# Start-up rework of the fp32r split matmul: one native piece, whole-piece loads, uniform two-block normalisation units

A Trainium2 kernel in raw Bass, reviewed for correctness before it was run.

## The reference

~~~python
import numpy as np
import jax
import jax.numpy as jnp
def _softmax(x, axis=-1):
    return jax.nn.softmax(x, axis=axis)
def _gelu(x):
    return jax.nn.gelu(x, approximate=True)
def _silu(x):
    return jax.nn.silu(x)
def _sigmoid(x):
    return jax.nn.sigmoid(x)
def _layernorm(x, axis=-1, eps=1e-05):
    m = jnp.mean(x, axis=axis, keepdims=True)
    v = jnp.var(x, axis=axis, keepdims=True)
    return (x - m) / jnp.sqrt(v + eps)
def _scatter_add(tgt, idx, src, axis=0):
    return tgt.at[idx].add(src)
def _segment_sum(src, seg, n):
    return jax.ops.segment_sum(src, seg, n)
kernel_name = 'mk_adj_preln_d1_adj_r2_30725a'
def setup_inputs(seed: int=0):
    np.random.seed(seed)
    _w = jnp.asarray
    def _rec_inputs():
        import jax
        import jax.numpy as jnp
        _gk = jax.random.key(seed)
        x = -0.0005207 + 1.001 * jax.random.normal(jax.random.fold_in(_gk, 1), (8192, 128), jnp.float32)
        _a = jax.random.bernoulli(jax.random.fold_in(_gk, 2), 0.00195312, (8192, 8192))
        _a = jnp.logical_or(_a, jnp.swapaxes(_a, -1, -2))
        _a = jnp.logical_or(_a, jnp.eye(8192, dtype=bool))
        _af = _a.astype(jnp.float32)
        _af = _af * jax.random.uniform(jax.random.fold_in(_gk, 3), (8192, 8192), jnp.float32, 0.05, 1)
        adj = _af
        return (x, adj)
    x, adj = _rec_inputs()
    def _L0_gnn_setup():
        import jax, jax.numpy as jnp
        import numpy as np
        ALPHA = 0.1
        N, F = (8192, 128)
        key = jax.random.key(seed)
        k1, k2, k3 = jax.random.split(key, 3)
        x = jax.random.normal(k1, (N, F), dtype=jnp.float32)
        adj = jax.random.uniform(k2, (N, N), dtype=jnp.float32)
        h = jax.random.normal(k3, (N, F), dtype=jnp.float32)
        return {'x': x, 'adj': adj, 'h': h}
    _L0_gnn_all = _L0_gnn_setup()
    _L0_gnn_in = {k: v for k, v in _L0_gnn_all.items() if k in ('h',)}
    del _L0_gnn_all
    return {'x': x, 'adj': adj, 'L0_gnn_h': _L0_gnn_in['h']}
def reference(x, adj, L0_gnn_h):
    import jax
    import jax.numpy as jnp
    def _L0_gnn_ref(x, adj, h):
        import jax, jax.numpy as jnp
        import numpy as np
        ALPHA = 0.1
        N, F = (8192, 128)
        return (1.0 - ALPHA) * (adj @ x) + ALPHA * h
    h = jnp.maximum(_layernorm(x, axis=-1), 0.0)
    x = x + _L0_gnn_ref(h, adj, L0_gnn_h)
    return x
_drawn_inputs = setup_inputs
def setup_inputs(seed=0):
    import zlib
    import numpy as np
    out = dict(_drawn_inputs(seed))
    spreads = {}
    factors = {'L0_gnn_h': 3.787}
    for name, (base, spread) in spreads.items():
        noise = np.random.default_rng([zlib.crc32(name.encode()), seed]).standard_normal(out[name].shape)
        drawn = base * np.exp(spread * noise) if base else spread * noise
        out[name] = jnp.asarray(drawn.astype(out[name].dtype))
    for name, factor in factors.items():
        out[name] = (out[name] * factor).astype(out[name].dtype)
    return out
~~~

## The kernel before

This version passed the check below.

~~~python
from contextlib import ExitStack
import concourse.bass as bass
from concourse import mybir
N, F = 8192, 128
P = 128
BLOCKS = N // P
SEG = 512
CHUNKS = N // SEG
QUAD = 4
PIECE = QUAD * SEG
ALPHA = 0.1
EPS = 1e-5
WIDE = 8
QUADS = WIDE // QUAD
WIDE_PIECES = BLOCKS * QUADS
TALL_PIECES = BLOCKS // QUAD
PIECES = WIDE_PIECES + (CHUNKS - WIDE) * TALL_PIECES
NATIVE_BLOCKS = 1
NATIVE = NATIVE_BLOCKS * QUADS
MIXED, MIXED_FROM = NATIVE - 1, QUAD // 2
RAW_SLOTS, SPLIT_SLOTS = 6, 3
EARLY, EARLY_LOW = 2, 40
PARTS = {_q: 2 for _q in range(EARLY)}
LOW_PARTS = {_q: 2 for _q in range(EARLY_LOW)}
PART = PIECE // 2
FINE = range(NATIVE, EARLY_LOW)
FINE_LOW = range(NATIVE, 10)
BY_SCALAR = [(0, 1), (1, 1)]
FIRST, UNIT = 4, 2
UNITS = [(0, FIRST)] + [(_b, _b + UNIT) for _b in range(FIRST, BLOCKS, UNIT)]
GROUPS = [(0, 1), (1, FIRST)] + UNITS[1:]
X_RING, H_RING = 24, 16
LATE = 20
LOAD_X_AT = {}
STATS_AT, AGGREGATE_AT, SHIFT_AT = {}, {}, {}
SCALE_AT, HIGH_H_AT = {}, {}
for _u in range(1, len(UNITS)):
    _a = UNITS[_u][0]
    _due = QUADS * _a
    if _a < LATE:
        LOAD_X_AT[_due - 5] = _u
        STATS_AT[_due - 6] = [_a, _a + 1]
        AGGREGATE_AT[_due - 4] = SHIFT_AT[_due - 3] = _u + 1
    else:
        LOAD_X_AT[_due - 6] = _u
        STATS_AT[_due - 6], STATS_AT[_due - 5] = [_a], [_a + 1]
        AGGREGATE_AT[_due - 5] = SHIFT_AT[_due - 4] = _u + 1
    SCALE_AT[_due - 2] = HIGH_H_AT[_due - 1] = _u
FINISH = [(0, WIDE_PIECES), (1, WIDE_PIECES + 3)]
for _j in range(1, CHUNKS - WIDE):
    FINISH.append((WIDE + _j - 1, WIDE_PIECES + TALL_PIECES * _j + 1))
    if _j + 1 < WIDE:
        FINISH.append((_j + 1, WIDE_PIECES + TALL_PIECES * _j + 8))
FINISH.append((CHUNKS - 1, PIECES))
FINISH_AT = {at: n for n, (_, at) in enumerate(FINISH)}
TURN_OF = {c: n for n, (c, _) in enumerate(FINISH)}
RES_RING = 8
RES_LOAD_AT, RES_SUM_AT = {}, {}
for _n, (_, _at) in enumerate(FINISH):
    RES_LOAD_AT[44 + 10 * _n if _n < RES_RING else _at - 9] = _n
    RES_SUM_AT[45 + 10 * _n if _n < RES_RING else _at - 8] = _n
WARM_UP = 22
def parts(q):
    n = PARTS.get(q, 1)
    width = PIECE // n
    return [(i, slice(i * width, (i + 1) * width)) for i in range(n)]
def ends(q, halves):
    if q == MIXED:
        return list(range(MIXED_FROM + 1, QUAD + 1))
    if q in FINE and halves is PARTS or q in FINE_LOW:
        return [1, 2, 3, 4]
    return [2, 4] if q in halves else [4]
def steps(q, halves):
    begin = MIXED_FROM if q == MIXED else 0
    for end in ends(q, halves):
        yield begin * PARTS.get(q, 1) // QUAD, slice(begin * SEG, end * SEG)
        begin = end
def steps_through(q, halves, seg=QUAD - 1):
    own = next(i for i, end in enumerate(ends(q, halves)) if seg < end) + 1
    return sum(len(ends(k, halves)) for k in range(MIXED, q)) + own
def part_of(q, seg):
    return seg * PARTS.get(q, 1) // QUAD
def unit_of(k):
    return 0 if k < FIRST else 1 + (k - FIRST) // UNIT
def pieces_of_chunk(c):
    if c < WIDE:
        return WIDE_PIECES - QUADS + c // QUAD + 1
    return WIDE_PIECES + (c - WIDE + 1) * TALL_PIECES
def build(nc, x, adj_early, adj_wide, adj_tall, res, out):
    fp32, fp32r, bf16 = mybir.dt.float32, mybir.dt.float32r, mybir.dt.bfloat16
    ALU = mybir.AluOpType
    ACT = mybir.ActivationFunctionType
    ctx = ExitStack()
    with ctx:
        def sb(name, shape, dt=fp32):
            return ctx.enter_context(nc.sbuf_tensor(name, shape, dt))
        def sem(name):
            return ctx.enter_context(nc.semaphore(name))
        h_hi = sb("h_hi", [P, BLOCKS, F], fp32r)
        h_lo = sb("h_lo", [P, BLOCKS, F], fp32r)
        raw = sb("raw", [P, RAW_SLOTS, PIECE])
        a_hi = sb("a_hi", [P, SPLIT_SLOTS, PIECE], fp32r)
        a_lo = sb("a_lo", [P, SPLIT_SLOTS, PIECE], fp32r)
        x_sb = sb("x_sb", [P, X_RING, F])
        h_full = sb("h_full", [P, H_RING, F])
        res_sb = sb("res_sb", [P, 2, SEG])
        residual = sb("residual", [P, RES_RING, SEG])
        finished = sb("finished", [P, 2, SEG])
        stats = sb("stats", [P, BLOCKS, 6])
        mean_var = sb("mean_var", [P, BLOCKS, 2])
        var_eps = sb("var_eps", [P, BLOCKS])
        exponent = sb("exponent", [P, FIRST])
        rstd = sb("rstd", [P, BLOCKS])
        shift = sb("shift", [P, BLOCKS])
        warm = sb("warm", [P, SEG // 2], bf16)
        acc = ctx.enter_context(nc.psum_tensor("acc", [P, WIDE, SEG], fp32))
        x_landed = [sem(f"x_landed{n}") for n in range(len(UNITS) + 1)]
        part_landed = [[sem(f"part_landed{s}_{i}") for i in range(2)] for s in range(RAW_SLOTS)]
        raw_landed = [sem(f"raw_landed{s}") for s in range(RAW_SLOTS)]
        res_landed = sem("res_landed")
        stored = [sem(f"stored{s}") for s in range(2)]
        warm_ready = sem("warm_ready")
        exponent_ready = sem("exponent_ready")
        stats_ready = sem("stats_ready")
        mean_var_ready = sem("mean_var_ready")
        var_eps_ready = sem("var_eps_ready")
        rstd_ready = sem("rstd_ready")
        positive_ready = sem("positive_ready")
        scale_ready = sem("scale_ready")
        first_h_ready = sem("first_h_ready")
        h_full_ready = sem("h_full_ready")
        h_hi_ready = sem("h_hi_ready")
        h_lo_ready = sem("h_lo_ready")
        hi_ready = sem("hi_ready")
        lo_ready = sem("lo_ready")
        piece_used = sem("piece_used")
        residual_ready = sem("residual_ready")
        finished_ready = sem("finished_ready")
        def landed_turn(q):
            return sum(1 for k in range(q % RAW_SLOTS, q + 1, RAW_SLOTS) if (k in PARTS) == (q in PARTS))
        def wait_landed(engine, q, i):
            if q in PARTS:
                engine.wait_ge(part_landed[q % RAW_SLOTS][i], 16 * landed_turn(q))
            else:
                engine.wait_ge(raw_landed[q % RAW_SLOTS], 16 * landed_turn(q))
        def load_part(engine, q, i, cols):
            n = PARTS[q]
            at = (i % (n // 2)) * (PIECE // n)
            engine.dma_start(raw[:, q % RAW_SLOTS, cols],
                             adj_early[q, i // (n // 2), :, at:at + PIECE // n]
                             ).then_inc(part_landed[q % RAW_SLOTS][i], 16)
        def in_x(k):
            return k % X_RING
        def in_h(k):
            return k % H_RING
        block = ctx.enter_context(nc.Block())
        @block.sync
        def _(sp):
            def load_x(n, a, b):
                if a >= X_RING:
                    sp.wait_ge(h_full_ready, unit_of(b - 1 - X_RING) + 1)
                sp.dma_start(x_sb[:, in_x(a):in_x(a) + b - a, :], x[:, a:b, :]).then_inc(x_landed[n], 16)
            def load_piece(q):
                if q >= RAW_SLOTS + NATIVE:
                    sp.wait_ge(lo_ready, steps_through(q - RAW_SLOTS, LOW_PARTS))
                elif q >= RAW_SLOTS:
                    sp.wait_ge(piece_used, q - RAW_SLOTS + 1)
                if q in PARTS:
                    for i, cols in parts(q):
                        if (q, i) not in BY_SCALAR:
                            load_part(sp, q, i, cols)
                else:
                    source = adj_wide[q - EARLY, :, :] if q < WIDE_PIECES else adj_tall[q - WIDE_PIECES, :, :]
                    sp.dma_start(raw[:, q % RAW_SLOTS, :], source).then_inc(raw_landed[q % RAW_SLOTS], 16)
            def load_residual(n):
                if n:
                    sp.wait_ge(residual_ready, n)
                sp.dma_start(res_sb[:, :, :], res[FINISH[n][0], :, :, :]).then_inc(res_landed, 16)
            def store(n):
                sp.wait_ge(finished_ready, n + 1)
                sp.dma_start(out[FINISH[n][0], :, :], finished[:, n % 2, :]).then_inc(stored[n % 2], 16)
            load_x(0, 0, 1)
            for q in range(PIECES):
                if q in LOAD_X_AT:
                    u = LOAD_X_AT[q]
                    load_x(u + 1, *UNITS[u])
                load_piece(q)
                if q in RES_LOAD_AT:
                    load_residual(RES_LOAD_AT[q])
                if q - RAW_SLOTS - 1 in FINISH_AT:
                    store(FINISH_AT[q - RAW_SLOTS - 1])
            last = len(FINISH) - 1
            sp.wait_ge(finished_ready, last + 1)
            sp.dma_start(out[FINISH[last][0], :, 0:SEG // 2],
                         finished[:, last % 2, 0:SEG // 2]).then_inc(stored[last % 2], 16)
            sp.wait_ge(finished_ready, last + 2)
            sp.dma_start(out[FINISH[last][0], :, SEG // 2:SEG],
                         finished[:, last % 2, SEG // 2:SEG]).then_inc(stored[last % 2], 16)
            sp.wait_ge(stored[(last + 1) % 2], 16 * ((last + 1) // 2))
            sp.wait_ge(stored[last % 2], 16 * (last // 2 + 2))
        @block.gpsimd
        def _(pool):
            nc.gpsimd.memset(warm[:, :], 0.0).then_inc(warm_ready, 1)
            nc.gpsimd.memset(exponent[:, :], -0.5).then_inc(exponent_ready, 1)
            pool.wait_ge(exponent_ready, 1)
            for g, (a, b) in enumerate(GROUPS):
                pool.wait_ge(var_eps_ready, g + 1)
                nc.gpsimd.tensor_tensor(rstd[:, a:b], var_eps[:, a:b], exponent[:, 0:b - a],
                                        ALU.pow).then_inc(rstd_ready, 1)
        @block.scalar
        def _(act):
            def scale_h(blocks):
                for k in blocks:
                    last = nc.scalar.activation(h_full[:, in_h(k), :], x_sb[:, in_x(k), :], ACT.Relu,
                                                bias=shift[:, k:k + 1], scale=rstd[:, k:k + 1])
                return last
            def high_h(u):
                act.wait_ge(h_full_ready, u + 1)
                a, b = UNITS[u]
                nc.scalar.activation(h_hi[:, a:b, :], h_full[:, in_h(a):in_h(a) + b - a, :],
                                     ACT.Copy).then_inc(h_hi_ready, 1)
            def scale_unit(u):
                a, b = UNITS[u]
                act.wait_ge(scale_ready, u + 1)
                if a >= H_RING:
                    act.wait_ge(h_lo_ready, unit_of(b - 1 - H_RING) + 1)
                scale_h(range(a, b)).then_inc(h_full_ready, 1)
            act.dma_start(x_sb[:, 1:FIRST, :], x[:, 1:FIRST, :]).then_inc(x_landed[1], 16)
            for q, i in BY_SCALAR:
                load_part(act, q, i, dict(parts(q))[i])
            act.wait_ge(scale_ready, 1)
            scale_h(range(1, FIRST)).then_inc(h_full_ready, 1)
            act.wait_ge(first_h_ready, 1)
            high_h(0)
            for q in range(MIXED, PIECES):
                for i, cols in steps(q, PARTS):
                    wait_landed(act, q, i)
                    if cols.start == 0 and q >= MIXED + SPLIT_SLOTS:
                        act.wait_ge(piece_used, q - SPLIT_SLOTS + 1)
                    nc.scalar.activation(a_hi[:, q % SPLIT_SLOTS, cols], raw[:, q % RAW_SLOTS, cols],
                                         ACT.Copy).then_inc(hi_ready, 1)
                if q in SCALE_AT:
                    scale_unit(SCALE_AT[q])
                if q in HIGH_H_AT:
                    high_h(HIGH_H_AT[q])
        @block.vector
        def _(dve):
            def statistics(k):
                return nc.vector.bn_stats(stats[:, k, :], x_sb[:, in_x(k), :])
            def wait_x(k):
                if k == UNITS[unit_of(k)][0]:
                    dve.wait_ge(x_landed[unit_of(k) + 1], 16)
            def aggregate(g):
                a, b = GROUPS[g]
                dve.wait_ge(stats_ready, g + 1)
                for k in range(a, b):
                    last = nc.vector.bn_aggr(mean_var[:, k, :], stats[:, k, :])
                last.then_inc(mean_var_ready, 1)
                dve.wait_ge(mean_var_ready, g + 1)
                nc.vector.tensor_scalar(var_eps[:, a:b], mean_var[:, a:b, 1], EPS, None,
                                        ALU.add).then_inc(var_eps_ready, 1)
            def make_shift(g):
                a, b = GROUPS[g]
                dve.wait_ge(rstd_ready, g + 1)
                nc.vector.scalar_tensor_tensor(out=shift[:, a:b], in0=mean_var[:, a:b, 0], scalar=-1.0,
                                               in1=rstd[:, a:b], op0=ALU.mult,
                                               op1=ALU.mult).then_inc(scale_ready, 1)
            def low_h(u):
                a, b = UNITS[u]
                dve.wait_ge(h_hi_ready, u + 1)
                nc.vector.tensor_tensor(h_lo[:, a:b, :], h_full[:, in_h(a):in_h(a) + b - a, :],
                                        h_hi[:, a:b, :].bitcast(fp32), ALU.subtract).then_inc(h_lo_ready, 1)
            def low_a(q):
                for _, cols in steps(q, LOW_PARTS):
                    dve.wait_ge(hi_ready, steps_through(q, PARTS, cols.stop // SEG - 1))
                    if cols.start == 0 and q >= MIXED + SPLIT_SLOTS:
                        dve.wait_ge(piece_used, q - SPLIT_SLOTS + 1)
                    nc.vector.tensor_tensor(a_lo[:, q % SPLIT_SLOTS, cols], raw[:, q % RAW_SLOTS, cols],
                                            a_hi[:, q % SPLIT_SLOTS, cols].bitcast(fp32),
                                            ALU.subtract).then_inc(lo_ready, 1)
            def add_residual(n):
                dve.wait_ge(res_landed, 16 * (n + 1))
                if n >= RES_RING:
                    dve.wait_ge(finished_ready, n - RES_RING + 1)
                nc.vector.scalar_tensor_tensor(out=residual[:, n % RES_RING, :], in0=res_sb[:, 1, :], scalar=ALPHA,
                                               in1=res_sb[:, 0, :], op0=ALU.mult,
                                               op1=ALU.add).then_inc(residual_ready, 1)
            def finish(n, cols):
                c = FINISH[n][0]
                if cols.start == 0:
                    dve.wait_ge(residual_ready, n + 1)
                    dve.wait_ge(piece_used, pieces_of_chunk(c))
                    if n >= 2:
                        dve.wait_ge(stored[n % 2], 16 * (n // 2))
                nc.vector.scalar_tensor_tensor(out=finished[:, n % 2, cols], in0=acc[:, c % WIDE, cols],
                                               scalar=1.0 - ALPHA, in1=residual[:, n % RES_RING, cols],
                                               op0=ALU.mult, op1=ALU.add).then_inc(finished_ready, 1)
            dve.wait_ge(x_landed[0], 16)
            statistics(0).then_inc(stats_ready, 1)
            aggregate(0)
            nc.vector.tensor_scalar(x_sb[:, 0, :], x_sb[:, 0, :], mean_var[:, 0, 0:1], 0.0, ALU.subtract,
                                    ALU.max).then_inc(positive_ready, 1)
            dve.wait_ge(positive_ready, 1)
            dve.wait_ge(rstd_ready, 1)
            nc.vector.tensor_scalar(h_full[:, 0, :], x_sb[:, 0, :], rstd[:, 0:1], None,
                                    ALU.mult).then_inc(first_h_ready, 1)
            dve.wait_ge(x_landed[1], 16)
            for k in range(1, FIRST):
                last = statistics(k)
            last.then_inc(stats_ready, 1)
            aggregate(1)
            make_shift(1)
            low_h(0)
            for q in range(MIXED, PIECES):
                low_a(q)
                for k in STATS_AT.get(q, []):
                    wait_x(k)
                    last = statistics(k)
                    if any(k == end - 1 for _, end in GROUPS):
                        last.then_inc(stats_ready, 1)
                if q in AGGREGATE_AT:
                    aggregate(AGGREGATE_AT[q])
                if q in SHIFT_AT:
                    make_shift(SHIFT_AT[q])
                if q in HIGH_H_AT:
                    low_h(HIGH_H_AT[q])
                if q in FINISH_AT:
                    finish(FINISH_AT[q], slice(0, SEG))
                if q in RES_SUM_AT:
                    add_residual(RES_SUM_AT[q])
            last = len(FINISH) - 1
            finish(last, slice(0, SEG // 2))
            finish(last, slice(SEG // 2, SEG))
        @block.tensor
        def _(pe):
            pe.wait_ge(warm_ready, 1)
            for _ in range(WARM_UP):
                nc.tensor.matmul(acc[:, WIDE - 1, 0:SEG // 2], warm[:, 0:P], warm[:, :], start=True, stop=True)
            pe.wait_ge(first_h_ready, 1)
            for q in range(NATIVE):
                k, quad = q // QUADS, q % QUADS
                for j in range(MIXED_FROM if q == MIXED else QUAD):
                    wait_landed(pe, q, part_of(q, j))
                    last = nc.tensor.matmul(acc[:, quad * QUAD + j, :], h_full[:, k, :],
                                            raw[:, q, j * SEG:(j + 1) * SEG], start=(k == 0), stop=False)
                if q < MIXED:
                    last.then_inc(piece_used, 1)
            k, quad, slot = MIXED // QUADS, MIXED % QUADS, MIXED % SPLIT_SLOTS
            pe.wait_ge(h_hi_ready, unit_of(k) + 1)
            for j in range(MIXED_FROM, QUAD):
                pe.wait_ge(hi_ready, steps_through(MIXED, PARTS, j))
                nc.tensor.matmul(acc[:, quad * QUAD + j, :], h_hi[:, k, :], a_hi[:, slot, j * SEG:(j + 1) * SEG],
                                 start=(k == 0), stop=False)
            pe.wait_ge(h_lo_ready, unit_of(k) + 1)
            for j in range(MIXED_FROM, QUAD):
                nc.tensor.matmul(acc[:, quad * QUAD + j, :], h_lo[:, k, :], a_hi[:, slot, j * SEG:(j + 1) * SEG],
                                 start=False, stop=False)
            for j in range(MIXED_FROM, QUAD):
                pe.wait_ge(lo_ready, steps_through(MIXED, LOW_PARTS, j))
                last = nc.tensor.matmul(acc[:, quad * QUAD + j, :], h_hi[:, k, :],
                                        a_lo[:, slot, j * SEG:(j + 1) * SEG], start=False, stop=False)
            last.then_inc(piece_used, 1)
            for q in range(NATIVE, WIDE_PIECES):
                k, quad, slot = q // QUADS, q % QUADS, q % SPLIT_SLOTS
                fresh = quad == 0 and (k == NATIVE_BLOCKS or k == UNITS[unit_of(k)][0])
                if fresh:
                    pe.wait_ge(h_hi_ready, unit_of(k) + 1)
                bounds = [0] + (ends(q, PARTS) if q in FINE else [2, 4])
                for half in [range(a, b) for a, b in zip(bounds, bounds[1:])]:
                    for j in half:
                        cols = slice(j * SEG, (j + 1) * SEG)
                        pe.wait_ge(hi_ready, steps_through(q, PARTS, j))
                        nc.tensor.matmul(acc[:, quad * QUAD + j, :], h_hi[:, k, :], a_hi[:, slot, cols],
                                         start=False, stop=False)
                    if fresh and half.start == 0:
                        pe.wait_ge(h_lo_ready, unit_of(k) + 1)
                    for j in half:
                        cols = slice(j * SEG, (j + 1) * SEG)
                        nc.tensor.matmul(acc[:, quad * QUAD + j, :], h_lo[:, k, :], a_hi[:, slot, cols],
                                         start=False, stop=False)
                for j in range(QUAD):
                    cols = slice(j * SEG, (j + 1) * SEG)
                    pe.wait_ge(lo_ready, steps_through(q, LOW_PARTS, j))
                    last = nc.tensor.matmul(acc[:, quad * QUAD + j, :], h_hi[:, k, :], a_lo[:, slot, cols],
                                            start=False, stop=(k == BLOCKS - 1))
                last.then_inc(piece_used, 1)
            for q in range(WIDE_PIECES, PIECES):
                c, p = WIDE + (q - WIDE_PIECES) // TALL_PIECES, (q - WIDE_PIECES) % TALL_PIECES
                slot, bank = q % SPLIT_SLOTS, acc[:, c % WIDE, :]
                if p == 0:
                    pe.wait_ge(finished_ready, TURN_OF[c % WIDE] + 1)
                pe.wait_ge(hi_ready, steps_through(q, PARTS))
                for b in range(QUAD):
                    k, cols = p * QUAD + b, slice(b * SEG, (b + 1) * SEG)
                    nc.tensor.matmul(bank, h_hi[:, k, :], a_hi[:, slot, cols], start=(k == 0), stop=False)
                    nc.tensor.matmul(bank, h_lo[:, k, :], a_hi[:, slot, cols], start=False, stop=False)
                pe.wait_ge(lo_ready, steps_through(q, LOW_PARTS))
                for b in range(QUAD):
                    k, cols = p * QUAD + b, slice(b * SEG, (b + 1) * SEG)
                    last = nc.tensor.matmul(bank, h_hi[:, k, :], a_lo[:, slot, cols], start=False,
                                            stop=(k == BLOCKS - 1))
                last.then_inc(piece_used, 1)
def kernel(x, adj, L0_gnn_h):
    import numpy as np
    import concourse.bacc as bacc
    from concourse.bass_utils import run_bass_kernel_spmd
    x, adj, h0 = np.asarray(x), np.asarray(adj), np.asarray(L0_gnn_h)
    wide = WIDE * SEG
    adj_wide = np.ascontiguousarray(
        adj[:wide].reshape(QUADS, QUAD, SEG, BLOCKS, P).transpose(3, 0, 4, 1, 2)
    ).reshape(WIDE_PIECES, P, PIECE)
    adj_early = np.ascontiguousarray(adj_wide[:EARLY].reshape(EARLY, P, 2, PART).transpose(0, 2, 1, 3))
    adj_tall = np.ascontiguousarray(
        adj[wide:].reshape(CHUNKS - WIDE, SEG, TALL_PIECES, QUAD, P).transpose(0, 2, 4, 3, 1)
    ).reshape(PIECES - WIDE_PIECES, P, PIECE)
    x_t = x.reshape(CHUNKS, SEG, F).transpose(0, 2, 1)
    h0_t = h0.reshape(CHUNKS, SEG, F).transpose(0, 2, 1)
    arrays = {
        "x_dram": np.ascontiguousarray(x.reshape(BLOCKS, P, F).transpose(1, 0, 2)),
        "early_dram": adj_early,
        "wide_dram": np.ascontiguousarray(adj_wide[EARLY:]),
        "tall_dram": adj_tall,
        "res_dram": np.ascontiguousarray(np.stack([x_t, h0_t], axis=2)),
    }
    nc = bacc.Bacc("TRN2", target_bir_lowering=False, num_devices=1)
    ins = [nc.dram_tensor(name, a.shape, mybir.dt.from_np(a.dtype), kind="ExternalInput").ap()
           for name, a in arrays.items()]
    out = nc.dram_tensor("out_dram", (CHUNKS, F, SEG), mybir.dt.float32, kind="ExternalOutput").ap()
    build(nc, *ins, out)
    result = run_bass_kernel_spmd(nc, [arrays], core_ids=[0]).results[0]["out_dram"]
    return np.ascontiguousarray(result.reshape(CHUNKS, F, SEG).transpose(0, 2, 1)).reshape(N, F)
~~~

## The change

The kernel computes x + 0.9·(adj @ relu(layernorm(x))) + 0.1·h, with each fp32 operand split into high and low fp32r parts. The change simplifies the opening. Only piece 0 is multiplied natively in fp32, and the piece that was half native and half split is gone. Every adjacency piece arrives as one DMA on one semaphore per raw slot. Normalisation runs in uniform units of two blocks, with the statistics of blocks 2 and 3 taken in the VectorE prologue, so the first split piece can start sooner and the early-load machinery disappears.

~~~diff
--- before.py
+++ after.py
@@ -14,28 +14,23 @@
 QUADS = WIDE // QUAD
 WIDE_PIECES = BLOCKS * QUADS
 TALL_PIECES = BLOCKS // QUAD
 PIECES = WIDE_PIECES + (CHUNKS - WIDE) * TALL_PIECES
-NATIVE_BLOCKS = 1
-NATIVE = NATIVE_BLOCKS * QUADS
-MIXED, MIXED_FROM = NATIVE - 1, QUAD // 2
+NATIVE = 1
 RAW_SLOTS, SPLIT_SLOTS = 6, 3
-EARLY, EARLY_LOW = 2, 40
-PARTS = {_q: 2 for _q in range(EARLY)}
-LOW_PARTS = {_q: 2 for _q in range(EARLY_LOW)}
-PART = PIECE // 2
+EARLY_LOW = 40
 FINE = range(NATIVE, EARLY_LOW)
 FINE_LOW = range(NATIVE, 10)
-BY_SCALAR = [(0, 1), (1, 1)]
-FIRST, UNIT = 4, 2
-UNITS = [(0, FIRST)] + [(_b, _b + UNIT) for _b in range(FIRST, BLOCKS, UNIT)]
-GROUPS = [(0, 1), (1, FIRST)] + UNITS[1:]
+UNIT = 2
+UNITS = [(_b, _b + UNIT) for _b in range(0, BLOCKS, UNIT)]
+GROUPS = [(0, 1), (1, UNIT)] + UNITS[1:]
 X_RING, H_RING = 24, 16
 LATE = 20
 LOAD_X_AT = {}
 STATS_AT, AGGREGATE_AT, SHIFT_AT = {}, {}, {}
 SCALE_AT, HIGH_H_AT = {}, {}
-for _u in range(1, len(UNITS)):
+LOAD_X_AT[1], SCALE_AT[QUADS], HIGH_H_AT[QUADS + 1] = 1, 1, 1
+for _u in range(2, len(UNITS)):
     _a = UNITS[_u][0]
     _due = QUADS * _a
     if _a < LATE:
         LOAD_X_AT[_due - 5] = _u
@@ -59,35 +54,28 @@
 for _n, (_, _at) in enumerate(FINISH):
     RES_LOAD_AT[44 + 10 * _n if _n < RES_RING else _at - 9] = _n
     RES_SUM_AT[45 + 10 * _n if _n < RES_RING else _at - 8] = _n
 WARM_UP = 22
-def parts(q):
-    n = PARTS.get(q, 1)
-    width = PIECE // n
-    return [(i, slice(i * width, (i + 1) * width)) for i in range(n)]
-def ends(q, halves):
-    if q == MIXED:
-        return list(range(MIXED_FROM + 1, QUAD + 1))
-    if q in FINE and halves is PARTS or q in FINE_LOW:
+HIGH, LOW = "a_hi", "a_lo"
+def ends(q, half):
+    if q in (FINE if half is HIGH else FINE_LOW):
         return [1, 2, 3, 4]
-    return [2, 4] if q in halves else [4]
-def steps(q, halves):
-    begin = MIXED_FROM if q == MIXED else 0
-    for end in ends(q, halves):
-        yield begin * PARTS.get(q, 1) // QUAD, slice(begin * SEG, end * SEG)
+    return [2, 4] if half is LOW and q < EARLY_LOW else [4]
+def steps(q, half):
+    begin = 0
+    for end in ends(q, half):
+        yield slice(begin * SEG, end * SEG)
         begin = end
-def steps_through(q, halves, seg=QUAD - 1):
-    own = next(i for i, end in enumerate(ends(q, halves)) if seg < end) + 1
-    return sum(len(ends(k, halves)) for k in range(MIXED, q)) + own
-def part_of(q, seg):
-    return seg * PARTS.get(q, 1) // QUAD
+def steps_through(q, half, seg=QUAD - 1):
+    own = next(i for i, end in enumerate(ends(q, half)) if seg < end) + 1
+    return sum(len(ends(k, half)) for k in range(NATIVE, q)) + own
 def unit_of(k):
-    return 0 if k < FIRST else 1 + (k - FIRST) // UNIT
+    return k // UNIT
 def pieces_of_chunk(c):
     if c < WIDE:
         return WIDE_PIECES - QUADS + c // QUAD + 1
     return WIDE_PIECES + (c - WIDE + 1) * TALL_PIECES
-def build(nc, x, adj_early, adj_wide, adj_tall, res, out):
+def build(nc, x, adj_wide, adj_tall, res, out):
     fp32, fp32r, bf16 = mybir.dt.float32, mybir.dt.float32r, mybir.dt.bfloat16
     ALU = mybir.AluOpType
     ACT = mybir.ActivationFunctionType
     ctx = ExitStack()
@@ -108,15 +96,14 @@
         finished = sb("finished", [P, 2, SEG])
         stats = sb("stats", [P, BLOCKS, 6])
         mean_var = sb("mean_var", [P, BLOCKS, 2])
         var_eps = sb("var_eps", [P, BLOCKS])
-        exponent = sb("exponent", [P, FIRST])
+        exponent = sb("exponent", [P, UNIT])
         rstd = sb("rstd", [P, BLOCKS])
         shift = sb("shift", [P, BLOCKS])
         warm = sb("warm", [P, SEG // 2], bf16)
         acc = ctx.enter_context(nc.psum_tensor("acc", [P, WIDE, SEG], fp32))
         x_landed = [sem(f"x_landed{n}") for n in range(len(UNITS) + 1)]
-        part_landed = [[sem(f"part_landed{s}_{i}") for i in range(2)] for s in range(RAW_SLOTS)]
         raw_landed = [sem(f"raw_landed{s}") for s in range(RAW_SLOTS)]
         res_landed = sem("res_landed")
         stored = [sem(f"stored{s}") for s in range(2)]
         warm_ready = sem("warm_ready")
@@ -135,21 +122,10 @@
         lo_ready = sem("lo_ready")
         piece_used = sem("piece_used")
         residual_ready = sem("residual_ready")
         finished_ready = sem("finished_ready")
-        def landed_turn(q):
-            return sum(1 for k in range(q % RAW_SLOTS, q + 1, RAW_SLOTS) if (k in PARTS) == (q in PARTS))
-        def wait_landed(engine, q, i):
-            if q in PARTS:
-                engine.wait_ge(part_landed[q % RAW_SLOTS][i], 16 * landed_turn(q))
-            else:
-                engine.wait_ge(raw_landed[q % RAW_SLOTS], 16 * landed_turn(q))
-        def load_part(engine, q, i, cols):
-            n = PARTS[q]
-            at = (i % (n // 2)) * (PIECE // n)
-            engine.dma_start(raw[:, q % RAW_SLOTS, cols],
-                             adj_early[q, i // (n // 2), :, at:at + PIECE // n]
-                             ).then_inc(part_landed[q % RAW_SLOTS][i], 16)
+        def wait_landed(engine, q):
+            engine.wait_ge(raw_landed[q % RAW_SLOTS], 16 * (q // RAW_SLOTS + 1))
         def in_x(k):
             return k % X_RING
         def in_h(k):
             return k % H_RING
@@ -161,18 +137,13 @@
                     sp.wait_ge(h_full_ready, unit_of(b - 1 - X_RING) + 1)
                 sp.dma_start(x_sb[:, in_x(a):in_x(a) + b - a, :], x[:, a:b, :]).then_inc(x_landed[n], 16)
             def load_piece(q):
                 if q >= RAW_SLOTS + NATIVE:
-                    sp.wait_ge(lo_ready, steps_through(q - RAW_SLOTS, LOW_PARTS))
+                    sp.wait_ge(lo_ready, steps_through(q - RAW_SLOTS, LOW))
                 elif q >= RAW_SLOTS:
                     sp.wait_ge(piece_used, q - RAW_SLOTS + 1)
-                if q in PARTS:
-                    for i, cols in parts(q):
-                        if (q, i) not in BY_SCALAR:
-                            load_part(sp, q, i, cols)
-                else:
-                    source = adj_wide[q - EARLY, :, :] if q < WIDE_PIECES else adj_tall[q - WIDE_PIECES, :, :]
-                    sp.dma_start(raw[:, q % RAW_SLOTS, :], source).then_inc(raw_landed[q % RAW_SLOTS], 16)
+                source = adj_wide[q, :, :] if q < WIDE_PIECES else adj_tall[q - WIDE_PIECES, :, :]
+                sp.dma_start(raw[:, q % RAW_SLOTS, :], source).then_inc(raw_landed[q % RAW_SLOTS], 16)
             def load_residual(n):
                 if n:
                     sp.wait_ge(residual_ready, n)
                 sp.dma_start(res_sb[:, :, :], res[FINISH[n][0], :, :, :]).then_inc(res_landed, 16)
@@ -224,19 +195,17 @@
                 act.wait_ge(scale_ready, u + 1)
                 if a >= H_RING:
                     act.wait_ge(h_lo_ready, unit_of(b - 1 - H_RING) + 1)
                 scale_h(range(a, b)).then_inc(h_full_ready, 1)
-            act.dma_start(x_sb[:, 1:FIRST, :], x[:, 1:FIRST, :]).then_inc(x_landed[1], 16)
-            for q, i in BY_SCALAR:
-                load_part(act, q, i, dict(parts(q))[i])
+            act.dma_start(x_sb[:, 1:UNIT, :], x[:, 1:UNIT, :]).then_inc(x_landed[1], 16)
             act.wait_ge(scale_ready, 1)
-            scale_h(range(1, FIRST)).then_inc(h_full_ready, 1)
+            scale_h(range(1, UNIT)).then_inc(h_full_ready, 1)
             act.wait_ge(first_h_ready, 1)
             high_h(0)
-            for q in range(MIXED, PIECES):
-                for i, cols in steps(q, PARTS):
-                    wait_landed(act, q, i)
-                    if cols.start == 0 and q >= MIXED + SPLIT_SLOTS:
+            for q in range(NATIVE, PIECES):
+                wait_landed(act, q)
+                for cols in steps(q, HIGH):
+                    if cols.start == 0 and q >= NATIVE + SPLIT_SLOTS:
                         act.wait_ge(piece_used, q - SPLIT_SLOTS + 1)
                     nc.scalar.activation(a_hi[:, q % SPLIT_SLOTS, cols], raw[:, q % RAW_SLOTS, cols],
                                          ACT.Copy).then_inc(hi_ready, 1)
                 if q in SCALE_AT:
@@ -270,11 +239,11 @@
                 dve.wait_ge(h_hi_ready, u + 1)
                 nc.vector.tensor_tensor(h_lo[:, a:b, :], h_full[:, in_h(a):in_h(a) + b - a, :],
                                         h_hi[:, a:b, :].bitcast(fp32), ALU.subtract).then_inc(h_lo_ready, 1)
             def low_a(q):
-                for _, cols in steps(q, LOW_PARTS):
-                    dve.wait_ge(hi_ready, steps_through(q, PARTS, cols.stop // SEG - 1))
-                    if cols.start == 0 and q >= MIXED + SPLIT_SLOTS:
+                for cols in steps(q, LOW):
+                    dve.wait_ge(hi_ready, steps_through(q, HIGH, cols.stop // SEG - 1))
+                    if cols.start == 0 and q >= NATIVE + SPLIT_SLOTS:
                         dve.wait_ge(piece_used, q - SPLIT_SLOTS + 1)
                     nc.vector.tensor_tensor(a_lo[:, q % SPLIT_SLOTS, cols], raw[:, q % RAW_SLOTS, cols],
                                             a_hi[:, q % SPLIT_SLOTS, cols].bitcast(fp32),
                                             ALU.subtract).then_inc(lo_ready, 1)
@@ -304,15 +273,21 @@
             dve.wait_ge(rstd_ready, 1)
             nc.vector.tensor_scalar(h_full[:, 0, :], x_sb[:, 0, :], rstd[:, 0:1], None,
                                     ALU.mult).then_inc(first_h_ready, 1)
             dve.wait_ge(x_landed[1], 16)
-            for k in range(1, FIRST):
+            for k in range(1, UNIT):
                 last = statistics(k)
             last.then_inc(stats_ready, 1)
             aggregate(1)
             make_shift(1)
+            for k in range(*UNITS[1]):
+                wait_x(k)
+                last = statistics(k)
+            last.then_inc(stats_ready, 1)
+            aggregate(2)
             low_h(0)
-            for q in range(MIXED, PIECES):
+            make_shift(2)
+            for q in range(NATIVE, PIECES):
                 low_a(q)
                 for k in STATS_AT.get(q, []):
                     wait_x(k)
                     last = statistics(k)
@@ -338,64 +313,48 @@
                 nc.tensor.matmul(acc[:, WIDE - 1, 0:SEG // 2], warm[:, 0:P], warm[:, :], start=True, stop=True)
             pe.wait_ge(first_h_ready, 1)
             for q in range(NATIVE):
                 k, quad = q // QUADS, q % QUADS
-                for j in range(MIXED_FROM if q == MIXED else QUAD):
-                    wait_landed(pe, q, part_of(q, j))
+                wait_landed(pe, q)
+                for j in range(QUAD):
                     last = nc.tensor.matmul(acc[:, quad * QUAD + j, :], h_full[:, k, :],
                                             raw[:, q, j * SEG:(j + 1) * SEG], start=(k == 0), stop=False)
-                if q < MIXED:
-                    last.then_inc(piece_used, 1)
-            k, quad, slot = MIXED // QUADS, MIXED % QUADS, MIXED % SPLIT_SLOTS
-            pe.wait_ge(h_hi_ready, unit_of(k) + 1)
-            for j in range(MIXED_FROM, QUAD):
-                pe.wait_ge(hi_ready, steps_through(MIXED, PARTS, j))
-                nc.tensor.matmul(acc[:, quad * QUAD + j, :], h_hi[:, k, :], a_hi[:, slot, j * SEG:(j + 1) * SEG],
-                                 start=(k == 0), stop=False)
-            pe.wait_ge(h_lo_ready, unit_of(k) + 1)
-            for j in range(MIXED_FROM, QUAD):
-                nc.tensor.matmul(acc[:, quad * QUAD + j, :], h_lo[:, k, :], a_hi[:, slot, j * SEG:(j + 1) * SEG],
-                                 start=False, stop=False)
-            for j in range(MIXED_FROM, QUAD):
-                pe.wait_ge(lo_ready, steps_through(MIXED, LOW_PARTS, j))
-                last = nc.tensor.matmul(acc[:, quad * QUAD + j, :], h_hi[:, k, :],
-                                        a_lo[:, slot, j * SEG:(j + 1) * SEG], start=False, stop=False)
-            last.then_inc(piece_used, 1)
+                last.then_inc(piece_used, 1)
             for q in range(NATIVE, WIDE_PIECES):
                 k, quad, slot = q // QUADS, q % QUADS, q % SPLIT_SLOTS
-                fresh = quad == 0 and (k == NATIVE_BLOCKS or k == UNITS[unit_of(k)][0])
+                fresh = q == NATIVE or quad == 0 and k == UNITS[unit_of(k)][0]
                 if fresh:
                     pe.wait_ge(h_hi_ready, unit_of(k) + 1)
-                bounds = [0] + (ends(q, PARTS) if q in FINE else [2, 4])
+                bounds = [0] + (ends(q, HIGH) if q in FINE else [2, 4])
                 for half in [range(a, b) for a, b in zip(bounds, bounds[1:])]:
                     for j in half:
                         cols = slice(j * SEG, (j + 1) * SEG)
-                        pe.wait_ge(hi_ready, steps_through(q, PARTS, j))
+                        pe.wait_ge(hi_ready, steps_through(q, HIGH, j))
                         nc.tensor.matmul(acc[:, quad * QUAD + j, :], h_hi[:, k, :], a_hi[:, slot, cols],
-                                         start=False, stop=False)
+                                         start=(k == 0), stop=False)
                     if fresh and half.start == 0:
                         pe.wait_ge(h_lo_ready, unit_of(k) + 1)
                     for j in half:
                         cols = slice(j * SEG, (j + 1) * SEG)
                         nc.tensor.matmul(acc[:, quad * QUAD + j, :], h_lo[:, k, :], a_hi[:, slot, cols],
                                          start=False, stop=False)
                 for j in range(QUAD):
                     cols = slice(j * SEG, (j + 1) * SEG)
-                    pe.wait_ge(lo_ready, steps_through(q, LOW_PARTS, j))
+                    pe.wait_ge(lo_ready, steps_through(q, LOW, j))
                     last = nc.tensor.matmul(acc[:, quad * QUAD + j, :], h_hi[:, k, :], a_lo[:, slot, cols],
                                             start=False, stop=(k == BLOCKS - 1))
                 last.then_inc(piece_used, 1)
             for q in range(WIDE_PIECES, PIECES):
                 c, p = WIDE + (q - WIDE_PIECES) // TALL_PIECES, (q - WIDE_PIECES) % TALL_PIECES
                 slot, bank = q % SPLIT_SLOTS, acc[:, c % WIDE, :]
                 if p == 0:
                     pe.wait_ge(finished_ready, TURN_OF[c % WIDE] + 1)
-                pe.wait_ge(hi_ready, steps_through(q, PARTS))
+                pe.wait_ge(hi_ready, steps_through(q, HIGH))
                 for b in range(QUAD):
                     k, cols = p * QUAD + b, slice(b * SEG, (b + 1) * SEG)
                     nc.tensor.matmul(bank, h_hi[:, k, :], a_hi[:, slot, cols], start=(k == 0), stop=False)
                     nc.tensor.matmul(bank, h_lo[:, k, :], a_hi[:, slot, cols], start=False, stop=False)
-                pe.wait_ge(lo_ready, steps_through(q, LOW_PARTS))
+                pe.wait_ge(lo_ready, steps_through(q, LOW))
                 for b in range(QUAD):
                     k, cols = p * QUAD + b, slice(b * SEG, (b + 1) * SEG)
                     last = nc.tensor.matmul(bank, h_hi[:, k, :], a_lo[:, slot, cols], start=False,
                                             stop=(k == BLOCKS - 1))
@@ -408,18 +367,16 @@
     wide = WIDE * SEG
     adj_wide = np.ascontiguousarray(
         adj[:wide].reshape(QUADS, QUAD, SEG, BLOCKS, P).transpose(3, 0, 4, 1, 2)
     ).reshape(WIDE_PIECES, P, PIECE)
-    adj_early = np.ascontiguousarray(adj_wide[:EARLY].reshape(EARLY, P, 2, PART).transpose(0, 2, 1, 3))
     adj_tall = np.ascontiguousarray(
         adj[wide:].reshape(CHUNKS - WIDE, SEG, TALL_PIECES, QUAD, P).transpose(0, 2, 4, 3, 1)
     ).reshape(PIECES - WIDE_PIECES, P, PIECE)
     x_t = x.reshape(CHUNKS, SEG, F).transpose(0, 2, 1)
     h0_t = h0.reshape(CHUNKS, SEG, F).transpose(0, 2, 1)
     arrays = {
         "x_dram": np.ascontiguousarray(x.reshape(BLOCKS, P, F).transpose(1, 0, 2)),
-        "early_dram": adj_early,
-        "wide_dram": np.ascontiguousarray(adj_wide[EARLY:]),
+        "wide_dram": adj_wide,
         "tall_dram": adj_tall,
         "res_dram": np.ascontiguousarray(np.stack([x_t, h0_t], axis=2)),
     }
     nc = bacc.Bacc("TRN2", target_bir_lowering=False, num_devices=1)
~~~

## The check

The check is the build for the chip, then a run in the instruction-level simulator with its race detector on. The run must end, and the outputs must be finite and agree with the reference within bounds. The ways it can end:

A. it passes
B. a data race: two accesses to the same memory (SBUF, PSUM or DRAM) that nothing orders, a PSUM bank conflict among them
C. a semaphore race: a wait that different increments can meet, or an increment or clear that is not ordered with a wait and can change what the wait sees
D. deadlock or hang: instructions wait on each other for ever, whether the build finds the cycle, the simulator stops, or the run times out
E. NaN or inf turns up in an output or on the way
F. wrong values: finite, but they differ from the reference by more than the check allows
G. a read of memory that was never written or still holds another tile's data, or an access out of bounds
H. the build refuses the kernel: no space, an operand or instruction that the hardware rules do not allow, or a check of the builder such as low-precision accumulation
I. the chip stops the program with an error

## The review, before the run

Constants now: `NATIVE = 1`, 256 pieces, 32 `UNITS` of two blocks, 33 `GROUPS` ((0,1), (1,2), (2,4), …). For u ≥ 1, unit u is group u+1.

**Start-up chain (least trusted).**
- VectorE takes block 0, then block 1 (`stats_ready` 2, `scale_ready` 1), then blocks 2 and 3 (`stats_ready` 3).
- It then runs `aggregate(2)`, `low_h(0)` and `make_shift(2)` (`scale_ready` 2).
- `wait_x(2)` waits on `x_landed[2]`, which SP raises from `LOAD_X_AT[1] = 1` without any prior wait.
- `low_h(0)` needs `h_hi_ready` 1. ScalarE raises it before its loop, needing only `scale_ready` 1 and `first_h_ready`.
- ScalarE at q=2 runs `scale_unit(1)` and waits for `scale_ready` 2, which VectorE reaches before its own loop. No cycle.
- At q=3, `high_h(1)` and `low_h(1)` bring `h_hi_ready` and `h_lo_ready` to 2. TensorE asks for 2 at q=4 (k=2, fresh).

**Later units.**
- For u=2: load before piece 3, stats at 2, aggregate(3) at 4 needing `stats_ready` 4, shift at 5, scale at 6 needing `scale_ready` 3, high at 7, use at 8.
- SP reaches a load at due−5 after issuing piece due−6, so statistics at due−6 do not block it.
- The hand-set keys 1, 2, 3 collide with nothing: generated `LOAD_X_AT` starts at 3, `SCALE_AT` at 6, `HIGH_H_AT` at 7.

**raw slots.**
- Piece q is load q//6+1 of its slot, matching `16 * (q // RAW_SLOTS + 1)`.
- Piece 6 waits `piece_used` 1, so TensorE has finished its native read of slot 0.
- Pieces from 7 wait `lo_ready` of piece q−6. Piece 1 is no longer read raw by TensorE, so this suffices.
- Each reload is issued after the earlier landing was awaited, so two increments of one `raw_landed` never race.

**Split slots.**
- Pieces 1, 2, 3 take slots 1, 2, 0 for the first time.
- From q=4 both writers wait for `piece_used` ≥ q−2, so piece q−3 is done.
- Piece 0 now increments too, so the count after piece q is q+1, as `pieces_of_chunk` assumes.

**Step counts.** `hi_ready` and `lo_ready` are incremented over `steps` and awaited by `steps_through`, both from `ends` and starting at NATIVE. For q=10..39, the low half ending at segment 2 waits for high step 2. Consistent.

**PSUM.**
- Piece 0 starts banks 0–3 natively. Piece 1 has k=0, so `start=(k == 0)` starts banks 4–7 once each, on the high product only.
- The Trainium skill's "PSUM — Partial Sum Buffer" says a starting matmul clears flags over its whole 2 KiB bank. Each segment is exactly one bank, and each start precedes that bank's accumulation.
- Warm-up in bank 7 is earlier in TensorE order and is cleared by piece 1.

**h coverage.** `fresh` is forced at q=1, so TensorE waits for unit 0's high and low parts. Pieces 2 and 3 use block 1 of the same unit. `high_h(0)` covers block 0 through `first_h_ready` and block 1 through `h_full_ready`.

**Rings.**
- x block 24 overwrites block 0. SP has by then waited on many `lo_ready` increments that follow VectorE's read, and on `h_full_ready` 1 for block 1.
- h_full block 16 waits `h_lo_ready` 1. ScalarE's `piece_used` waits cover TensorE's native read of block 0.

**Layout and names.**
- `wide_dram` is now the full array, indexed `adj_wide[q, :, :]`. Argument order matches the dictionary.
- No use of FIRST, MIXED, PARTS, EARLY, `parts` or `part_of` remains.
- `exponent` is two wide and no group exceeds two.
- SBUF use does not grow, and there are fewer semaphores.

**Numerics.** The same three-product split now also covers the half piece that used to be native. Its error scale is that of the other pieces.

Chances: A 94%, B 1.5%, C 0.5%, D 1.5%, E 0.5%, F 1%, G 0.5%, H 0.5%, I 0%.
Forecast: A

## The result

The version passed the check. It also gave the right result on a Trainium2 chip.

## Why

The version passed with the race detector on and gave the right result on the chip. No run with a part left out is shown, so every slip below is reasoned from the code and was not run.

**The start-up of unit 1.** The generating loop now begins at u=2. Blocks 2 and 3 are prepared by hand: `LOAD_X_AT[1], SCALE_AT[QUADS], HIGH_H_AT[QUADS + 1] = 1, 1, 1` plus the VectorE prologue.
- SP issues the load at q=1, where no slot wait applies, and raises `x_landed[2]`. That is what `wait_x(2)` needs.
- VectorE brings `stats_ready` to 3. `aggregate(2)` and `make_shift(2)` then bring `scale_ready` to 2.
- In the middle, `low_h(0)` waits for `h_hi_ready` 1. ScalarE raises it ahead of its loop, needing only `scale_ready` 1 and `first_h_ready`, both produced earlier in VectorE's order. There is no cycle.

Had the loop kept u=1 in place of the hand-set keys and the prologue for blocks 2 and 3, its formulas would give load key −1, statistics key −2 and aggregate key 0. SP visits from 0 and VectorE from 1, so all three would be skipped. `make_shift(2)` at q=1 would then wait for a `rstd_ready` of 3 that never comes.

**Piece 1 as the first split piece.** It has k=0 and quad=1, which raises two points.
- `start=(k == 0)` on the high product opens banks 4 to 7, one bank per segment. The low-part products keep `start=False`. The old line had `start=False` throughout. Leaving it would have let the sums of banks 4 to 6 depend on old bits and old bank contents. In bank 7 the warm-up's `start` matmuls had cleared the old bits and written zeros to columns 0 to 255.
- `fresh = q == NATIVE or quad == 0 and k == UNITS[unit_of(k)][0]` forces the waits on `h_hi_ready` and `h_lo_ready`. Without the first clause, pieces 1 to 3 would not be fresh. TensorE would read `h_lo` with nothing ordering it after `low_h(0)`, since `lo_ready` is awaited only later.

**The count in `piece_used`.** Piece 0 increments as before (the old `if q < MIXED` already let it), now without a condition, so the count after piece q is still q+1. Piece 6 reloads slot 0 after `piece_used` 1, which is TensorE's last native read. At q=4 both split writers wait for 2, so piece 1 is finished in split slot 1. Without piece 0's increment the total would stop at 255, and the last chunk waits for 256.

**One semaphore per raw slot.** `engine.wait_ge(raw_landed[q % RAW_SLOTS], 16 * (q // RAW_SLOTS + 1))` is sound only if no two loads of a slot are in flight together. The Trainium skill's "DMA: Bandwidth & Descriptors" warns that two such loads can fill each other's count.
- Piece 6 waits for TensorE, which awaited piece 0's landing.
- From piece 7 on, SP waits for all `lo_ready` steps of piece q−6.
- The last of those steps follows ScalarE's last high step, which followed the landing wait.

The same chain orders both readers of the slot before the overwrite.

**Step counts.** `steps` and `steps_through` both draw on `ends`, and the loops that run `steps` and the sum in `steps_through` both start at `NATIVE`. Producers and waiters therefore cannot drift apart, even for pieces 10 to 39, where the high half has four steps and the low half two.

**What is not settled.** The size of the error and the time gained or lost are not shown.

## On a chip

The Trainium skill's "PSUM — Partial Sum Buffer" says data and written-bits persist from earlier kernels on the core. The code covers this by starting every bank's accumulation group with a `start` matmul, and the chip run shown gave the right result. Nothing shown tells how fast the version runs.

## The review in hindsight

The forecast was A, and it was right. The deciding step was the start-up trace, marked as least trusted: it followed VectorE through `aggregate(2)`, `low_h(0)` and `make_shift(2)`, checked that ScalarE's `high_h(0)` comes ahead of its loop, and concluded "No cycle."

Two further steps closed the places where an old line would have been wrong in the new layout. One was "`fresh` is forced at q=1". The other was "Piece 1 has k=0, so `start=(k == 0)` starts banks 4–7 once each".

There is one small slip: "Piece 0 now increments too" reads as a change, but the old code already counted piece 0. There is also one small gap. The generated schedule was counted out only for u=2, and units from block 20 on, which use the `else` branch, were not worked. Counting u=9 and u=10 shows no clash: their loads fall at 31 and 34 and their aggregates at 32 and 35.

## What to carry to other kernels

When a special opening is removed, list each general line that now handles the first trip, and check its start flag, its forced waits and its count with that trip's numbers. Evaluate generated schedule keys at the lowest index, because a key below a loop's first trip is silently skipped. When several loads share one semaphore per slot, show that each reload is issued only after someone has awaited the previous landing.
